# A change to a kernel

A Trainium2 kernel in raw Bass. Each change is traced through the code before it is run; then its result is given, and at the end why.

## The inputs

The reference program's inputs, by name, type and shape:

~~~text
x: float32 [32, 128, 2048]
cond_128: float32 [32, 128]
fside_S_0: float32 [128]
L0_cond_weight: float32 [128, 32, 9]
L0_cond_c_weight: float32 [128, 128]
L1_cond_W0: float32 [128, 128]
L1_cond_b0: float32 [128]
L1_cond_W1: float32 [128, 128]
L1_cond_b1: float32 [128]
L1_cond_W2: float32 [128, 8]
L1_cond_b2: float32 [8]
L1_cond_weight: float32 [8, 128, 128, 1]
L1_cond_bias_k: float32 [8, 128]
L2_cond_W0: float32 [128, 128]
L2_cond_b0: float32 [128]
L2_cond_W1: float32 [128, 128]
L2_cond_b1: float32 [128]
L2_cond_W2: float32 [128, 8]
L2_cond_b2: float32 [8]
L2_cond_weight: float32 [8, 128, 128, 1]
L2_cond_bias_k: float32 [8, 128]
L3_cond_weight: float32 [128, 32, 9]
L3_cond_c_weight: float32 [128, 128]
~~~

## The kernel

This version passes the check below. Parts that the changes do not touch are left out, as marked.

~~~python
from contextlib import ExitStack
import concourse.bass as bass
from concourse import mybir
F32 = mybir.dt.float32
F32R = mybir.dt.float32r
ALU = mybir.AluOpType
ACT = mybir.ActivationFunctionType
AX = mybir.AxisListType
N, C, L = 32, 128, 2048
G = 4
GC = C // G
TAPS, PAD = 9, 4
PH = C // GC
S = L // PH
SHIFTS = TAPS + PH - 1
TURNS = 3 * SHIFTS
K = 8
D = 128
DMA = 16
RELAY = G * DMA
ATT = 2 * K
BIAS = 2 * G + 1
def conditioned_residual_kernel(nc, x, cond, side, conv0_w, ctx0_w, mix1, mix2, conv3_w, ctx3_w, out):
    ctx = ExitStack()
    with ctx:
        def sb(name, shape, dt=F32):
            return ctx.enter_context(nc.sbuf_tensor(name, shape, dt))
# ... lines 28 to 34 stand in the diff
        y_lo = sb("y_lo", [C, G, S], F32R)
        z_hi = sb("z_hi", [C, PH, S + 2], F32R)
        z_lo = sb("z_lo", [C, PH, S + 2], F32R)
        out_taps = sb("out_taps", [C, G, S])
        out_planes = sb("out_planes", [C, PH, S])
        out_sb = [sb(f"out_sb{i}", [C, L]) for i in range(2)]
        taps_hi = [sb(f"taps_hi{l}", [C, SHIFTS, C], F32R) for l in range(2)]
        taps_lo = [sb(f"taps_lo{l}", [C, SHIFTS, C], F32R) for l in range(2)]
        mix1_w = sb("mix1_w", [C, K, C])
        mix2_wT = sb("mix2_wT", [C, K, C])
# ... lines 45 to 51 left out
        att_tab = sb("att_tab", [C, N, ATT])
        agg = sb("agg", [C, 2, N])
        bias_tab = sb("bias_tab", [C, N, BIAS])
        ident = sb("ident", [C, C])
# ... lines 56 to 61 stand in the diff
        repeat = [o0[0:GC, 736 + C * l:736 + C * l + C] for l in range(2)]
        mixed_terms = o0[:, 1024:1024 + N * K].rearrange("c (n k) -> c n k", k=K)
# ... lines 64 to 79 stand in the diff
        att = [soft[:, 16 + K * l:16 + K * l + K] for l in range(2)]
        att_max = [soft[:, 32 + l:33 + l] for l in range(2)]
        att_sum = [soft[:, 34 + l:35 + l] for l in range(2)]
        att_inv = [soft[:, 36 + l:37 + l] for l in range(2)]
        attT_sb = sb("attT_sb", [K, 2, N])
        spread = sb("spread", [N, N, 2 * K])
        ps = ctx.enter_context(nc.psum_tensor("ps", [C, 8, 512], F32))
        conv_w_in = [sem(f"conv_w_in{l}") for l in range(2)]
        ctx_w_in = [sem(f"ctx_w_in{l}") for l in range(2)]
        cond_arrived = sem("cond_arrived")
        side_in = sem("side_in")
        repeat_done = sem("repeat_done")
# ... lines 92 to 98 stand in the diff
        mix1_arrived = sem("mix1_arrived")
        mix2_arrived = sem("mix2_arrived")
        ident_step = sem("ident_step")
# ... lines 102 to 116 stand in the diff
        hidden_done = sem("hidden_done")
        logits_psum = sem("logits_psum")
        max_done = sem("max_done")
        exp_done = sem("exp_done")
# ... lines 121 to 125 left out
        att_tab_done = sem("att_tab_done")
        agg_psum = sem("agg_psum")
        agg_done = sem("agg_done")
        mixed_psum = sem("mixed_psum")
        mixed_step = sem("mixed_step")
        mix2T_psum = sem("mix2T_psum")
# ... lines 132 to 141 stand in the diff
        y_hi_done = sem("y_hi_done")
        y_lo_done = sem("y_lo_done")
        mats_step = sem("mats_step")
        prod_done = sem("prod_done")
        prod_summed = sem("prod_summed")
        prod_hi_done = sem("prod_hi_done")
        prod_lo_done = sem("prod_lo_done")
# ... lines 149 to 161 left out
        def wait(eng, s, value):
            if not isinstance(value, int) or value > 0:
                eng.wait_ge(s, value)
        class Step:
            def __init__(self, half, parity):
                self.half, self.parity, self.i = half, parity, 2 * half + parity
            def has(self, d):
                return not isinstance(self.half, int) or 0 <= self.i + d < N
            def at(self, i):
                return isinstance(self.half, int) and self.i == i
            def par(self, d):
                return (self.parity + d) % 2
            def pair(self, d):
                return self.half + (self.parity + d) // 2
        LOOP = (1, (N - 4) // 2)
        ALL = [Step(i // 2, i % 2) for i in range(N + 1)]
# ... lines 178 to 198 stand in the diff
                sp.wait_ge(out_act, 2 * (b + 1))
                sp.wait_ge(out_dve, 2 * (b + 1))
                wait(sp, out_woven, b)
# ... lines 202 to 204 left out
            def store(t, d):
                b = t.i + d
                sp.wait_ge(out_woven, b + 1)
                sp.dma_start(out[b], out_sb[t.par(d)][:, :]).then_inc(out_stored[t.par(d)], DMA)
            def spread_mix_w(t, d):
                b = t.i + d
                sp.wait_ge(prod_hi_done, b + 1)
                sp.wait_ge(prod_lo_done, b + 1)
                wait(sp, mix_done, PH * (b - 1))
                for p in range(PH):
                    sp.dma_start(mix_w[t.par(d)][rows(p), :, :, :].rearrange("o g h z -> o g (h z)").bitcast(F32),
                                 prod[:, :, :].rearrange("m h z -> m (h z)").bitcast(F32))\
                      .then_inc(mix_w_spread[t.par(d)], DMA)
# ... lines 218 to 241 stand in the diff
                if g < 2:
                    sp.wait_ge(out_act, 2 * b + g + 1)
                else:
                    sp.wait_ge(out_dve, 2 * b + g - 1)
                if g == 0:
                    sp.wait_ge(out_woven, b)
                sp.dma_start(out_planes[rows(g), :, :], out_taps[:, g, :])\
                  .then_inc(last_relaid[g], DMA)
            for h in range(2):
                sp.wait_ge(last_woven[h], 1)
                sp.dma_start(out[b, :, h * L // 2:(h + 1) * L // 2], out_sb[b % 2][:, h * L // 2:(h + 1) * L // 2])\
                  .then_inc(out_stored[b % 2], DMA)
            sp.wait_ge(out_stored[0], DMA * (N // 2))
# ... lines 255 to 267 stand in the diff
                wait(pool, out_stored[t.par(d)], DMA * t.pair(d))
# ... lines 269 to 276 stand in the diff
            pool.wait_ge(ident_step, 1)
# ... lines 278 to 303 stand in the diff
        @block.scalar
# ... lines 305 to 313 stand in the diff
                    act.wait_ge(conv0_done, G * b + g + 1)
                    act.activation(y_hi[:, g, :], ps[:, bank(t, 0) + g, :], ACT.Identity,
                                   bias=bias_tab[:, b, g:g + 1]).then_inc(y_hi_done, 1)
            def high_z(t):
                b = t.i
                if t.at(0):
                    act.wait_ge(bias_tab_done, 3)
                for h in range(2):
                    act.wait_ge(mix_done, PH * b + 2 * h + 2)
                    k = bank(t, 0) + 2 * h
                    act.activation(z_hi[:, 2 * h:2 * h + 2, 1:S + 1], ps[:, k:k + 2, :], ACT.Identity,
                                   bias=bias_tab[:, b, 2 * G:BIAS]).then_inc(z_hi_done, 1)
            def evac_out(t, d):
                b = t.i + d
                wait(act, out_relaid, RELAY * b)
                for g in range(2):
                    act.wait_ge(conv3_done, G * b + g + 1)
                    act.activation(out_taps[:, g, :], ps[:, bank(t, d) + g, :], ACT.Identity,
                                   bias=bias_tab[:, b, G + g:G + g + 1]).then_inc(out_act, 1)
            def weave_last(h):
                s = slice(0, S // 2)
                act.activation(out_sb[1][:, 0:L // 2].rearrange("c (s p) -> c p s", p=PH), out_planes[:, :, s],
# ... lines 336 to 406 stand in the diff
            act.wait_ge(out_stored[1], DMA * (N // 2 - 1))
            weave_last(0)
        @block.vector
        def _(dve):
# ... lines 411 to 417 stand in the diff
                for g in range(G):
                    dve.wait_ge(y_hi_done, G * b + g + 1)
                    dve.scalar_tensor_tensor(out=y_lo[:, g, :], in0=ps[:, bank(t, 0) + g, :],
                                             scalar=bias_tab[:, b, g:g + 1],
                                             in1=y_hi[:, g, :].bitcast(F32), op0=ALU.add, op1=ALU.subtract)\
                       .then_inc(y_lo_done, 1)
            def low_z(t):
                b = t.i
                for h in range(2):
                    dve.wait_ge(z_hi_done, 2 * b + h + 1)
                    k = bank(t, 0) + 2 * h
                    dve.scalar_tensor_tensor(out=z_lo[:, 2 * h:2 * h + 2, 1:S + 1], in0=ps[:, k:k + 2, :],
                                             scalar=bias_tab[:, b, 2 * G:BIAS],
                                             in1=z_hi[:, 2 * h:2 * h + 2, 1:S + 1].bitcast(F32),
                                             op0=ALU.add, op1=ALU.subtract).then_inc(z_lo_done, 1)
            def evac_out(t, d):
                b = t.i + d
                wait(dve, out_relaid, RELAY * b)
                for g in range(2, G):
                    dve.wait_ge(conv3_done, G * b + g + 1)
                    dve.tensor_scalar(out_taps[:, g, :], ps[:, bank(t, d) + g, :],
                                      bias_tab[:, b, G + g:G + g + 1], None, ALU.add).then_inc(out_dve, 1)
            def mix_matrices(t, d):
# ... lines 441 to 446 stand in the diff
                            dve.wait_ge(mats_step, 2 * K * b + 2 * (k - 1) + l + 1)
                        inputs = [w[:, k, :], (src if k else ident)[:, :]]
                        o = dst[:, :]
                        if l == 0 and k == K - 1:
                            inputs = [a.rearrange("m (g o) -> m g o", g=G) for a in inputs]
                            o = o.rearrange("m (o g) -> m g o", g=G)
                        dve.scalar_tensor_tensor(out=o, in0=inputs[0], scalar=att_tab[:, b, K * l + k:K * l + k + 1],
                                                 in1=inputs[1], op0=ALU.mult, op1=ALU.add).then_inc(mats_step, 1)
            def split_product(t, d):
                b = t.i + d
                dve.wait_ge(prod_done, G * (b + 1))
                wait(dve, mix_w_spread[t.par(d - 1)], RELAY * (t.pair(d - 1) + 1) if not (t.at(-d)) else 0)
                at = prod_at(t, d)
                dve.tensor_reduce(out=prod_sum[:, :], in_=at.rearrange("m r z -> m z r"), axis=AX.X, op=ALU.add)\
                   .then_inc(prod_summed, 1)
                dve.wait_ge(prod_summed, b + 1)
                dve.tensor_copy(prod[:, 0, :], prod_sum[:, :]).then_inc(prod_hi_done, 1)
                dve.wait_ge(prod_hi_done, b + 1)
# ... lines 465 to 483 stand in the diff
                dve.tensor_copy(bias_tab[:, :, G * l:G * l + G],
# ... lines 485 to 533 stand in the diff
                dve.wait_ge(att_step, 2 * l + 1)
                dve.tensor_scalar(att[l], att_exp[l], att_inv[l], None, ALU.mult).then_inc(att_step, 1)
            dve.wait_ge(att_step, 4)
            dve.tensor_tensor(out=spread[:, :, :],
# ... lines 538 to 566 stand in the diff
            for l in range(2):
# ... lines 568 to 577 stand in the diff
            dve.wait_ge(out_stored[1], DMA * (N // 2 - 1))
            dve.tensor_copy(out_sb[1][:, L // 2:L].rearrange("c (s p) -> c p s", p=PH), out_planes[:, :, S // 2:S])\
               .then_inc(last_woven[1], 1)
        @block.tensor
# ... lines 582 to 589 stand in the diff
                        if n == TURNS - 1:
                            tile.then_inc(done, 1)
# ... lines 592 to 601 stand in the diff
                    pe.wait_ge(z_lo_done, 2 * (b + 1))
                conv_turns(bank(t, d), 1, z_hi, z_lo, conv3_done, turns)
            def product(t, d):
# ... lines 605 to 611 stand in the diff
                    for r in range(G):
                        pe.matmul(at[:, r, :], mat1[rows(r), :], mat2T[rows(r), :], start=True, stop=True)\
                          .then_inc(prod_done, 1)
            def mix(t):
# ... lines 616 to 622 stand in the diff
                    for h, a in ((0, y_hi), (0, y_lo), (1, y_hi)):
                        for p in range(PH):
                            tile = pe.matmul(ps[:, bank(t, 0) + p, :], w[rows(p), g, h, :], a[rows(p), g, :],
                                             start=(n == 0), stop=(n == 3 * G - 1))
                            if n == 3 * G - 1:
                                tile.then_inc(mix_done, 1)
# ... lines 629 to 665 stand in the diff
                pe.wait_ge(repeat_done, 2)
                pe.wait_ge(side_steps_done, 1)
                for l in range(2):
                    pe.matmul(ps[:, 7, 256 + 128 * l:384 + 128 * l], repeat[l],
                              side_steps.rearrange("o g n -> o (g n)"), start=True, stop=False)
                    for g in range(G):
                        o = ps[:, 7, 256 + 128 * l + N * g:256 + 128 * l + N * g + N]
                        last = pe.matmul(o, ctx_rep[l][:, 128 * g:128 * g + 128], condT, start=False,
                                         stop=(g == G - 1))
                last.then_inc(bias_psum, 1)
            def hidden(m):
                pe.wait_ge(hidden_w_in[m], 2 * DMA)
                if m == 0:
                    pe.wait_ge(condT_done, 1)
                else:
                    pe.wait_ge(hidden_done, 2)
                for l in range(2):
                    at = 64 + 32 * (2 * m + l)
                    last = pe.matmul(ps[:, 6, at:at + 32], mlp_w[l][m], condT if m == 0 else hid[l][0],
                                     start=True, stop=True)
                last.then_inc(hidden_psum, 1)
            def logits():
                pe.wait_ge(hidden_done, 4)
                pe.wait_ge(key_w_in, 2 * DMA)
                pe.wait_ge(key_b_in, 2 * DMA)
                for l in range(2):
                    o = ps[0:N, 6, 192 + K * l:192 + K * l + K]
# ... lines 693 to 738 stand in the diff
            for t in ALL[2 * LOOP[1]:]:
                one(t)
# ... lines 741 to 763 left out
~~~

## The check

Each version is built for the chip and then run in the instruction-level simulator with its race detector on. The run must end, and the outputs must be finite and agree with the reference within bounds. A version can fail by a data race, a semaphore race, a deadlock, NaN or inf, wrong values, a read of memory that it has not written, or a refusal by the build. The simulator fills memory that was never written with NaN and refuses most reads of bytes that still belong to an earlier tile.

## Change 1, to the kernel above

~~~diff
--- before.py
+++ after.py
@@ -28,7 +28,6 @@
         def sem(name):
             return ctx.enter_context(nc.semaphore(name))
         x_in = [sb(f"x_in{i}", [C, L]) for i in range(2)]
-        x_planes = sb("x_planes", [C, PH, S])
         x_hi = [sb(f"x_hi{i}", [C, PH, S + 2], F32R) for i in range(2)]
         x_lo = [sb(f"x_lo{i}", [C, PH, S + 2], F32R) for i in range(2)]
         y_hi = sb("y_hi", [C, G, S], F32R)
@@ -56,6 +55,9 @@
         fold = sb("fold", [C, GC])
         ones = sb("ones", [GC, C])
         o0, o1 = out_sb[0], out_sb[1]
+        mlp_col = sb("mlp_col", [C, N + 4])
+        condT = mlp_col[:, 0:N]
+        taps_raw = [sb(f"taps_raw{l}", [C, TAPS, GC]) for l in range(2)]
         conv_in = [o0[:, 288 * l:288 * l + GC * TAPS].rearrange("o (c k) -> o c k", k=TAPS) for l in range(2)]
         side_groups = o0[0:G, 576:576 + GC]
         side_steps = o0[0:GC, 608:608 + G * N].rearrange("o (g n) -> o g n", g=G)
@@ -64,16 +66,15 @@
         mixed_sum = o0[:, 1280:1280 + N]
         ctx_rep = [o1[:, 512 * l:512 * l + 512] for l in range(2)]
         mlp_w = [[o1[:, 1024 + 256 * l + 128 * m:1152 + 256 * l + 128 * m] for m in range(2)] for l in range(2)]
-        mlp_b = [[o1[:, 1536 + 2 * l + m:1537 + 2 * l + m] for m in range(2)] for l in range(2)]
+        mlp_rows = out_planes[0:4, 0, 160:288]
+        mlp_b = [[mlp_col[:, N + 2 * l + m:N + 2 * l + m + 1] for m in range(2)] for l in range(2)]
         key_w = [o1[:, 1544 + K * l:1544 + K * l + K] for l in range(2)]
         key_b = [o1[0:1, 1560 + K * l:1560 + K * l + K] for l in range(2)]
         bias_k = [o1[0:K, 1576 + 128 * l:1704 + 128 * l] for l in range(2)]
         hid = [[o1[:, 1832 + 32 * (2 * l + m):1864 + 32 * (2 * l + m)] for m in range(2)] for l in range(2)]
         op = out_planes[:, :, :].rearrange("c p s -> c (p s)")
-        blocks = op[:, 0:TAPS * C].rearrange("o (t m) -> o t m", t=TAPS)
-        ctx_in = [op[:, 1152 + 128 * l:1280 + 128 * l] for l in range(2)]
-        condT = op[:, 1408:1408 + N]
-        cond_in = op[0:N, 1440:1568]
+        ctx_in = [op[:, 288 + 128 * l:416 + 128 * l] for l in range(2)]
+        cond_in = op[0:N, 0:128]
         mix2_in = out_taps[:, 0:G // 2, :].rearrange("o g (k i) -> o (g k) i", i=C)
         soft = sb("soft", [N, 64])
         att_exp = [soft[:, K * l:K * l + K] for l in range(2)]
@@ -92,7 +93,6 @@
         sideT_psum = sem("sideT_psum")
         side_steps_done = sem("side_steps_done")
         hidden_w_in = [sem(f"hidden_w_in{m}") for m in range(2)]
-        hidden_b_in = sem("hidden_b_in")
         key_w_in = sem("key_w_in")
         key_b_in = sem("key_b_in")
         bias_k_in = sem("bias_k_in")
@@ -102,15 +102,16 @@
         bias_tab_zeroed = sem("bias_tab_zeroed")
         fold_done = sem("fold_done")
         taps_zeroed = sem("taps_zeroed")
-        blocks_step = sem("blocks_step")
-        taps_psum = sem("taps_psum")
+        taps_raw_step = [sem(f"taps_raw_step{l}") for l in range(2)]
         taps_hi_done = [sem(f"taps_hi_done{l}") for l in range(2)]
         taps_lo_done = [sem(f"taps_lo_done{l}") for l in range(2)]
+        mlp_rows_in = sem("mlp_rows_in")
         condT_psum = sem("condT_psum")
         condT_done = sem("condT_done")
         ctxT_psum = sem("ctxT_psum")
         ctx_rep_done = sem("ctx_rep_done")
         gelu_tables = sem("gelu_tables")
+        exp_tables = sem("exp_tables")
         bias_psum = sem("bias_psum")
         bias_tab_done = sem("bias_tab_done")
         hidden_psum = sem("hidden_psum")
@@ -132,10 +133,8 @@
         mix2T_done = sem("mix2T_done")
         halo_done = sem("halo_done")
         x0_halves = [sem(f"x0_half{h}") for h in range(2)]
-        x0_planed = sem("x0_planed")
         x0_high = sem("x0_high")
         x_loaded = [sem(f"x_loaded{i}") for i in range(2)]
-        x_planed = sem("x_planed")
         x_hi_done = sem("x_hi_done")
         x_lo_done = sem("x_lo_done")
         conv0_done = sem("conv0_done")
@@ -178,21 +177,23 @@
         def bank(t, d):
             return G * t.par(d)
         def prod_at(t, d):
-            if t.at(-d) or t.at(1 - d):
+            if t.at(-d):
                 return ps[:, 6:7, 384:512]
             return ps[:, bank(t, d - 1):bank(t, d - 1) + G, 0:C]
+        def planes(buf, s):
+            return buf[:, PH * s.start:PH * s.stop].rearrange("c (s p) -> c p s", p=PH)
+        def half(h):
+            return slice(h * S // 2, (h + 1) * S // 2)
         def phase_columns(w, l, p):
             view = w[l][:, p:p + TAPS, :]
             return view[:, :, GC * p:GC * p + GC] if l == 0 else view[:, :, p:C:PH]
         def rows(r):
             return slice(GC * r, GC * r + GC)
-        def blocks_seen(l):
-            return (2 + G) if l == 0 else 2 * (2 + G) - 1
         @block.sync
         def _(sp):
             def load_x(t, d):
                 b = t.i + d
-                sp.wait_ge(x_planed, b - 1)
+                wait(sp, x_lo_done, b - 1)
                 sp.dma_start(x_in[t.par(d)][:, :], x[b]).then_inc(x_loaded[t.par(d)], DMA)
             def relay_out(t, d):
                 b = t.i + d
@@ -218,24 +219,27 @@
             def one(t):
                 if t.has(-2) and not t.at(N + 1):
                     relay_out(t, -2)
-                if t.has(4):
-                    load_x(t, 4)
                 if t.has(-2) and not t.at(N + 1):
                     store(t, -2)
                 if t.has(1):
                     spread_mix_w(t, 1)
+                if t.has(4):
+                    load_x(t, 4)
             sp.dma_start(conv_in[0], conv0_w).then_inc(conv_w_in[0], DMA)
             for h in range(2):
                 sp.dma_start(x_in[0][:, h * L // 2:(h + 1) * L // 2], x[0, :, h * L // 2:(h + 1) * L // 2])\
                   .then_inc(x0_halves[h], DMA)
+            sp.dma_start(conv_in[1], conv3_w).then_inc(conv_w_in[1], DMA)
+            sp.dma_start(x_in[1][:, :], x[1]).then_inc(x_loaded[1], DMA)
             sp.dma_start(mix2_in, mix2[6].rearrange("k o i -> o k i")).then_inc(mix2_arrived, DMA)
-            sp.dma_start(x_in[1][:, :], x[1]).then_inc(x_loaded[1], DMA)
             sp.dma_start(mix1_w[:, :, :], mix1[6].rearrange("k o i -> o k i")).then_inc(mix1_arrived, DMA)
             zero = Step(0, 0)
             load_x(zero, 2)
+            spread_mix_w(zero, 0)
+            spread_mix_w(zero, 1)
             load_x(zero, 3)
-            spread_mix_w(zero, 0)
-            for t in ALL:
+            load_x(zero, 4)
+            for t in ALL[1:]:
                 one(t)
             b = N - 1
             for g in range(G):
@@ -255,13 +259,6 @@
             sp.wait_ge(out_stored[1], DMA * (N // 2 + 1))
         @block.gpsimd
         def _(pool):
-            def plane_x(t, d):
-                b = t.i + d
-                pool.wait_ge(x_loaded[t.par(d)], DMA * (t.pair(d) + t.par(d)))
-                pool.wait_ge(x_lo_done, b)
-                pool.wait_ge(x_hi_done, b)
-                pool.tensor_copy(x_planes[:, :, :], x_in[t.par(d)][:, :].rearrange("c (s p) -> c p s", p=PH))\
-                    .then_inc(x_planed, 1)
             def weave_out(t, d):
                 b = t.i + d
                 pool.wait_ge(out_relaid, RELAY * (b + 1))
@@ -269,8 +266,6 @@
                 pool.tensor_copy(out_sb[t.par(d)][:, :].rearrange("c (s p) -> c p s", p=PH), out_planes[:, :, :])\
                     .then_inc(out_woven, 1)
             def one(t):
-                if t.has(2):
-                    plane_x(t, 2)
                 if t.has(-2) and not t.at(N + 1):
                     weave_out(t, -2)
             pool.memset(ident[:, :], 0.0).then_inc(ident_step, 1)
@@ -278,26 +273,27 @@
             pool.affine_select(out=ident[:, :], in_=ident[:, :], compare_op=ALU.not_equal, fill=1.0, base=0,
                                pattern=[[-1, C]], channel_multiplier=1).then_inc(ident_step, 1)
             pool.memset(ones[:, :], 1.0).then_inc(ident_step, 1)
-            for l, m in enumerate((mix1, mix2)):
-                pool.dma_start(mlp_b[l][0], m[1].rearrange("(c a) -> c a", a=1)).then_inc(hidden_b_in, DMA)
-                pool.dma_start(mlp_b[l][1], m[3].rearrange("(c a) -> c a", a=1)).then_inc(hidden_b_in, DMA)
-            for w in (taps_hi[0], taps_lo[0], taps_hi[1], taps_lo[1]):
-                pool.memset(w[:, 0:PH - 1, :].bitcast(F32), 0.0).then_inc(taps_zeroed, 1)
-                pool.memset(w[:, TAPS:SHIFTS, :].bitcast(F32), 0.0).then_inc(taps_zeroed, 1)
-            for buf in x_hi + x_lo + [z_hi, z_lo]:
-                pool.memset(buf[:, :, 0:S + 2:S + 1].bitcast(F32), 0.0).then_inc(halo_done, 1)
-            pool.memset(bias_tab[:, :, :], 0.0).then_inc(bias_tab_zeroed, 1)
+            pool.memset(fold[:, :], 0.0).then_inc(fold_done, 1)
+            for g in range(G):
+                pool.wait_ge(fold_done, g + 1)
+                pool.affine_select(out=fold[:, :], in_=fold[:, :], compare_op=ALU.not_equal, fill=1.0, base=-GC * g,
+                                   pattern=[[-1, GC]], channel_multiplier=1).then_inc(fold_done, 1)
+            for l in range(2):
+                for w in (taps_hi[l], taps_lo[l]):
+                    pool.memset(w[:, 0:PH - 1, :].bitcast(F32), 0.0).then_inc(taps_zeroed, 1)
+                    pool.memset(w[:, TAPS:SHIFTS, :].bitcast(F32), 0.0).then_inc(taps_zeroed, 1)
+                if l == 0:
+                    for buf in x_hi + x_lo + [z_hi, z_lo]:
+                        pool.memset(buf[:, :, 0:S + 2:S + 1].bitcast(F32), 0.0).then_inc(halo_done, 1)
             pool.wait_ge(ident_step, 2)
             unit = ident[0:GC, 0:GC]
             pool.tensor_copy(repeat[0].rearrange("r (p o) -> r p o", p=PH),
                              unit.rearrange("r (a o) -> r a o", a=1).to_broadcast([GC, PH, GC])).then_inc(repeat_done, 1)
             pool.tensor_copy(repeat[1].rearrange("r (o p) -> r o p", p=PH),
                              unit.rearrange("r (o a) -> r o a", a=1).to_broadcast([GC, GC, PH])).then_inc(repeat_done, 1)
-            for l, m in enumerate((mix1, mix2)):
-                pool.dma_start(key_b[l], m[5].rearrange("(a k) -> a k", a=1)).then_inc(key_b_in, DMA)
+            pool.memset(bias_tab[:, :, :], 0.0).then_inc(bias_tab_zeroed, 1)
             for l, m in enumerate((mix1, mix2)):
                 pool.dma_start(bias_k[l], m[7]).then_inc(bias_k_in, DMA)
-            plane_x(Step(0, 0), 1)
             for t in ALL:
                 one(t)
         HALOS = 6
@@ -305,9 +301,9 @@
         def _(act):
             def high_x(t, d):
                 b, p = t.i + d, t.par(d)
-                act.wait_ge(x_planed, b + 1)
+                act.wait_ge(x_loaded[p], DMA * (t.pair(d) + p))
                 wait(act, conv0_done, G * (b - 1))
-                act.activation(x_hi[p][:, :, 1:S + 1], x_planes[:, :, :], ACT.Copy).then_inc(x_hi_done, 1)
+                act.activation(x_hi[p][:, :, 1:S + 1], planes(x_in[p], slice(0, S)), ACT.Copy).then_inc(x_hi_done, 1)
             def high_y(t):
                 b = t.i
                 for g in range(G):
@@ -336,71 +332,80 @@
                                ACT.Copy).then_inc(last_woven[h], 1)
             def taps_high(l, p):
                 act.wait_ge(taps_zeroed, 4 * (l + 1))
-                act.wait_ge(taps_psum, l + 1)
-                act.activation(phase_columns(taps_hi, l, p),
-                               ps[:, 4, 0:TAPS * GC].rearrange("c (t o) -> c t o", t=TAPS), ACT.Copy)\
+                act.wait_ge(taps_raw_step[l], 2)
+                act.activation(phase_columns(taps_hi, l, p), taps_raw[l][:, :, :], ACT.Copy)\
                    .then_inc(taps_hi_done[l], 1)
             def gelus(m):
                 act.wait_ge(hidden_psum, m + 1)
-                act.wait_ge(hidden_b_in, 4 * DMA)
                 for l in range(2):
                     act.activation(hid[l][m], ps[:, 6, 64 + 32 * (2 * m + l):96 + 32 * (2 * m + l)], ACT.Gelu,
                                    bias=mlp_b[l][m]).then_inc(hidden_done, 1)
             def mix2_transposed(h):
                 act.wait_ge(mix2T_psum, h + 1)
-                act.activation(mix2_wT[:, 4 * h:4 * h + 4, :].rearrange("i k o -> i (k o)"), ps[:, 4 + h, :],
+                act.activation(mix2_wT[:, 4 * h:4 * h + 4, :].rearrange("i k o -> i (k o)"), ps[:, 4, :],
                                ACT.Copy).then_inc(mix2T_done, 1)
             def one(t):
-                if t.has(0) and not t.at(0):
+                if t.has(0) and not t.at(1):
                     high_y(t)
-                if t.has(2):
+                if t.has(2) and not t.at(1):
                     high_x(t, 2)
                 if t.has(-1):
                     evac_out(t, -1)
+                if t.at(1):
+                    high_x(t, 2)
                 if t.has(0):
                     high_z(t)
             act.dma_start(cond_in, cond).then_inc(cond_arrived, DMA)
+            for l, m in enumerate((mix1, mix2)):
+                for n in range(2):
+                    act.dma_start(mlp_rows[2 * l + n:2 * l + n + 1, :], m[1 + 2 * n].rearrange("(a c) -> a c", a=1))\
+                       .then_inc(mlp_rows_in, DMA)
+            for l, m in enumerate((mix1, mix2)):
+                act.dma_start(mlp_w[l][0], m[0]).then_inc(hidden_w_in[0], DMA)
             act.wait_ge(ident_step, 3)
             act.activation(soft[0:1, 40:41], ones[0:1, 0:1], ACT.Gelu).then_inc(gelu_tables, 1)
-            act.dma_start(mlp_w[0][0], mix1[0]).then_inc(hidden_w_in[0], DMA)
-            act.dma_start(mlp_w[1][0], mix2[0]).then_inc(hidden_w_in[0], DMA)
-            act.dma_start(mlp_w[0][1], mix1[2]).then_inc(hidden_w_in[1], DMA)
-            act.dma_start(mlp_w[1][1], mix2[2]).then_inc(hidden_w_in[1], DMA)
-            act.dma_start(ctx_in[0], ctx0_w).then_inc(ctx_w_in[0], DMA)
-            act.dma_start(ctx_in[1], ctx3_w).then_inc(ctx_w_in[1], DMA)
-            act.dma_start(side_groups, side.rearrange("(g o) -> g o", g=G)).then_inc(side_in, DMA)
+            for l, m in enumerate((mix1, mix2)):
+                act.dma_start(mlp_w[l][1], m[2]).then_inc(hidden_w_in[1], DMA)
+            for p in range(PH):
+                taps_high(0, p)
             for l, m in enumerate((mix1, mix2)):
                 act.dma_start(key_w[l], m[4]).then_inc(key_w_in, DMA)
-            act.dma_start(conv_in[1], conv3_w).then_inc(conv_w_in[1], DMA)
+                act.dma_start(key_b[l], m[5].rearrange("(a k) -> a k", a=1)).then_inc(key_b_in, DMA)
+            def high_x0(h):
+                act.wait_ge(x0_halves[h], DMA)
+                act.activation(x_hi[0][:, :, 1 + half(h).start:1 + half(h).stop], planes(x_in[0], half(h)), ACT.Copy)\
+                   .then_inc((x0_high, x_hi_done)[h], 1)
+            act.wait_ge(halo_done, HALOS)
+            high_x0(0)
+            act.dma_start(side_groups, side.rearrange("(g o) -> g o", g=G)).then_inc(side_in, DMA)
+            for l, w in enumerate((ctx0_w, ctx3_w)):
+                act.dma_start(ctx_in[l], w).then_inc(ctx_w_in[l], DMA)
+            high_x0(1)
+            gelus(0)
             for p in range(PH):
-                taps_high(0, p)
-            gelus(0)
-            act.wait_ge(halo_done, HALOS)
-            for h in range(2):
-                act.wait_ge((x0_planed, x_planed)[h], 1)
-                s = slice(h * S // 2, (h + 1) * S // 2)
-                act.activation(x_hi[0][:, :, 1 + s.start:1 + s.stop], x_planes[:, :, s], ACT.Copy)\
-                   .then_inc((x0_high, x_hi_done)[h], 1)
+                taps_high(1, p)
             gelus(1)
+            act.activation(soft[0:1, 41:42], ones[0:1, 0:1], ACT.Exp).then_inc(exp_tables, 1)
+            act.wait_ge(max_done, 2)
+            for l in range(2):
+                act.activation(att_exp[l], ps[0:N, 6, 192 + K * l:192 + K * l + K], ACT.Exp,
+                               bias=att_max[l], accum_out=att_sum[l]).then_inc(exp_done, 1)
             act.wait_ge(ctxT_psum, 2)
             for l in range(2):
                 rep = ctx_rep[l].rearrange(("d (g q o) -> d g q o", "d (g o q) -> d g q o")[l], g=G, q=PH)
                 for q in range(PH):
                     act.activation(rep[:, :, q, :], ps[:, 7, 128 * l:128 * l + 128].rearrange("d (g o) -> d g o", g=G),
                                    ACT.Copy).then_inc(ctx_rep_done, 1)
-            act.wait_ge(max_done, 2)
-            for l in range(2):
-                act.activation(att_exp[l], ps[0:N, 6, 192 + K * l:192 + K * l + K], ACT.Exp,
-                               bias=att_max[l], accum_out=att_sum[l]).then_inc(exp_done, 1)
-            act.wait_ge(bias_tab_done, 2)
-            zero = Step(0, 0)
-            high_y(zero)
             mix2_transposed(0)
             mix2_transposed(1)
+            zero = Step(0, 0)
             high_x(zero, 1)
-            for p in range(PH):
-                taps_high(1, p)
-            for t in ALL:
+            act.wait_ge(bias_tab_done, 2)
+            high_y(zero)
+            high_z(zero)
+            high_y(Step(0, 1))
+            high_x(zero, 2)
+            for t in ALL[1:]:
                 one(t)
             for g in range(G):
                 act.wait_ge(last_relaid[g], DMA)
@@ -411,7 +416,7 @@
             def low_x(t, d):
                 b, p = t.i + d, t.par(d)
                 dve.wait_ge(x_hi_done, b + 1)
-                dve.tensor_tensor(out=x_lo[p][:, :, 1:S + 1], in0=x_planes[:, :, :],
+                dve.tensor_tensor(out=x_lo[p][:, :, 1:S + 1], in0=planes(x_in[p], slice(0, S)),
                                   in1=x_hi[p][:, :, 1:S + 1].bitcast(F32), op=ALU.subtract).then_inc(x_lo_done, 1)
             def low_y(t):
                 b = t.i
@@ -441,6 +446,8 @@
                 b = t.i + d
                 wait(dve, prod_done, G * b)
                 for k in range(K):
+                    if b == 0:
+                        dve.wait_ge(mix2T_done, 1 + k // 4)
                     for l, (w, mat, acc) in enumerate(((mix1_w, mat1, acc1), (mix2_wT, mat2T, acc2))):
                         src, dst = (acc, mat) if k % 2 else (mat, acc)
                         if k:
@@ -465,19 +472,16 @@
                 dve.tensor_tensor(out=prod[:, 1, :], in0=prod_sum[:, :], in1=prod[:, 0, :].bitcast(F32),
                                   op=ALU.subtract)\
                    .then_inc(prod_lo_done, 1)
-            def tap_blocks(l):
+            def turn_taps(l):
                 dve.wait_ge(conv_w_in[l], DMA)
-                wait(dve, taps_psum, l)
-                for g in range(G):
-                    dve.tensor_copy(blocks[rows(g), :, rows(g)], conv_in[l][rows(g), :, :].rearrange("o c t -> o t c"))\
-                       .then_inc(blocks_step, 1)
-                dve.wait_ge(blocks_step, blocks_seen(l) - 1)
-                dve.tensor_tensor(out=blocks[:, PAD, :], in0=blocks[:, PAD, :], in1=ident[:, :], op=ALU.add)\
-                   .then_inc(blocks_step, 1)
+                dve.transpose(taps_raw[l][:, :, :], conv_in[l].rearrange("o c t -> o t c")).then_inc(taps_raw_step[l], 1)
+                dve.wait_ge(fold_done, 1 + G)
+                dve.wait_ge(taps_raw_step[l], 1)
+                dve.tensor_tensor(out=taps_raw[l][:, PAD, :], in0=taps_raw[l][:, PAD, :], in1=fold[:, :], op=ALU.add)\
+                   .then_inc(taps_raw_step[l], 1)
             def taps_low(l, p):
-                dve.wait_ge(taps_hi_done[l], PH)
-                dve.tensor_tensor(out=phase_columns(taps_lo, l, p),
-                                  in0=ps[:, 4, 0:TAPS * GC].rearrange("c (t o) -> c t o", t=TAPS),
+                dve.wait_ge(taps_hi_done[l], p + 1)
+                dve.tensor_tensor(out=phase_columns(taps_lo, l, p), in0=taps_raw[l][:, :, :],
                                   in1=phase_columns(taps_hi, l, p).bitcast(F32), op=ALU.subtract)\
                    .then_inc(taps_lo_done[l], 1)
             def bias_table(l):
@@ -485,49 +489,52 @@
                                 ps[:, 7, 256 + 128 * l:384 + 128 * l].rearrange("c (g n) -> c n g", g=G))\
                    .then_inc(bias_tab_done, 1)
             def one(t):
+                if t.at(1):
+                    low_y(t)
                 if t.has(1):
                     mix_matrices(t, 1)
-                if not t.at(0) and t.has(0):
+                if t.has(0) and not t.at(1):
                     low_y(t)
                 if t.has(1):
                     split_product(t, 1)
-                if t.has(2):
+                if t.has(2) and not t.at(1):
                     low_x(t, 2)
                 if t.has(-1):
                     evac_out(t, -1)
+                if t.at(1):
+                    low_x(t, 1)
                 if t.has(0):
                     low_z(t)
+                if t.at(1):
+                    low_x(t, 2)
+            def low_x0(h):
+                dve.wait_ge(halo_done, HALOS)
+                dve.wait_ge((x0_high, x_hi_done)[h], 1)
+                s = slice(1 + half(h).start, 1 + half(h).stop)
+                last = dve.tensor_tensor(out=x_lo[0][:, :, s], in0=planes(x_in[0], half(h)),
+                                         in1=x_hi[0][:, :, s].bitcast(F32), op=ALU.subtract)
+                if h == 1:
+                    last.then_inc(x_lo_done, 1)
             zero = Step(0, 0)
-            dve.memset(blocks, 0.0).then_inc(blocks_step, 1)
-            dve.wait_ge(ident_step, 2)
-            for g in range(G):
-                dve.tensor_copy(fold[rows(g), :], ident[rows(g), rows(g)]).then_inc(fold_done, 1)
-            dve.wait_ge(blocks_step, 1)
-            tap_blocks(0)
-            dve.wait_ge(condT_psum, 1)
-            dve.tensor_copy(condT, ps[:, 6, 0:N]).then_inc(condT_done, 1)
-            for h in range(2):
-                dve.wait_ge(x0_halves[h], DMA)
-                dve.tensor_copy(x_planes[:, :, h * S // 2:(h + 1) * S // 2],
-                                x_in[0][:, h * L // 2:(h + 1) * L // 2].rearrange("c (s p) -> c p s", p=PH))\
-                   .then_inc((x0_planed, x_planed)[h], 1)
+            turn_taps(0)
+            dve.wait_ge(taps_zeroed, 4)
             for p in range(PH):
                 taps_low(0, p)
-            dve.wait_ge(halo_done, HALOS)
-            dve.wait_ge(x_planed, 1)
-            for h in range(2):
-                dve.wait_ge((x0_high, x_hi_done)[h], 1)
-                s = slice(h * S // 2, (h + 1) * S // 2)
-                half = dve.tensor_tensor(out=x_lo[0][:, :, 1 + s.start:1 + s.stop], in0=x_planes[:, :, s],
-                                         in1=x_hi[0][:, :, 1 + s.start:1 + s.stop].bitcast(F32), op=ALU.subtract)
-            half.then_inc(x_lo_done, 1)
+            dve.wait_ge(condT_psum, 2)
+            dve.tensor_copy(mlp_col[:, :], ps[:, 6, 0:N + 4]).then_inc(condT_done, 1)
+            low_x0(0)
+            turn_taps(1)
+            low_x0(1)
+            dve.wait_ge(taps_zeroed, 8)
+            for p in range(PH):
+                taps_low(1, p)
+            dve.wait_ge(logits_psum, 1)
+            for l in range(2):
+                dve.tensor_reduce(out=att_max[l], in_=ps[0:N, 6, 192 + K * l:192 + K * l + K], axis=AX.X, op=ALU.max,
+                                  negate=True).then_inc(max_done, 1)
             dve.wait_ge(sideT_psum, 1)
             dve.tensor_copy(side_steps, ps[0:GC, 5, 0:G].rearrange("o (g a) -> o g a", a=1)
                             .to_broadcast([GC, G, N])).then_inc(side_steps_done, 1)
-            dve.wait_ge(logits_psum, 1)
-            for l in range(2):
-                dve.tensor_reduce(out=att_max[l], in_=ps[0:N, 6, 192 + K * l:192 + K * l + K], axis=AX.X, op=ALU.max,
-                                  negate=True).then_inc(max_done, 1)
             for l in range(2):
                 dve.wait_ge(exp_done, l + 1)
                 dve.reciprocal(att_inv[l], att_sum[l]).then_inc(att_step, 1)
@@ -538,29 +545,24 @@
                               in0=soft[:, 16:32].rearrange("n (a k) -> n a k", a=1).to_broadcast([N, N, 2 * K]),
                               in1=ident[0:N, 0:N].rearrange("n (m a) -> n m a", a=1).to_broadcast([N, N, 2 * K]),
                               op=ALU.mult).then_inc(spread_done, 1)
-            dve.wait_ge(bias_psum, 1)
-            dve.wait_ge(bias_tab_zeroed, 1)
-            bias_table(0)
-            bias_table(1)
             dve.wait_ge(attT_psum, 1)
             dve.tensor_copy(attT_sb[:, :, :], ps[0:K, 6, 256:320].rearrange("k (l n) -> k l n", l=2))\
                .then_inc(attT_done, 1)
             dve.wait_ge(att_tab_psum, 1)
             dve.tensor_copy(att_tab[:, :, :], ps[:, 5, :].rearrange("c (n k) -> c n k", n=N)).then_inc(att_tab_done, 1)
-            low_y(zero)
             dve.wait_ge(att_tab_done, 1)
             dve.wait_ge(mix1_arrived, DMA)
-            dve.wait_ge(mix2T_done, 2)
             mix_matrices(zero, 0)
             dve.wait_ge(agg_psum, 1)
             dve.tensor_copy(agg[:, :, :], ps[:, 6, 320:384].rearrange("c (l n) -> c l n", l=2)).then_inc(agg_done, 1)
+            dve.wait_ge(bias_psum, 1)
+            dve.wait_ge(bias_tab_zeroed, 1)
+            bias_table(0)
+            bias_table(1)
+            dve.wait_ge(mixed_psum, 1)
+            dve.tensor_tensor(out=mixed_terms, in0=ps[:, 4, 0:N * K].rearrange("c (k n) -> c n k", k=K),
+                              in1=att_tab[:, :, K:2 * K], op=ALU.mult).then_inc(mixed_step, 1)
             split_product(zero, 0)
-            dve.wait_ge(x_planed, 2)
-            low_x(zero, 1)
-            tap_blocks(1)
-            dve.wait_ge(mixed_psum, 1)
-            dve.tensor_tensor(out=mixed_terms, in0=ps[:, 7, 0:N * K].rearrange("c (k n) -> c n k", k=K),
-                              in1=att_tab[:, :, K:2 * K], op=ALU.mult).then_inc(mixed_step, 1)
             dve.wait_ge(mixed_step, 1)
             dve.tensor_reduce(out=mixed_sum, in_=mixed_terms, axis=AX.X, op=ALU.add).then_inc(mixed_step, 1)
             dve.wait_ge(agg_done, 1)
@@ -568,10 +570,13 @@
                 dve.wait_ge(mixed_step, 2 + l)
                 dve.tensor_tensor(out=mixed_sum if l == 0 else bias_tab[:, 0:N, 2 * G], in0=mixed_sum,
                                   in1=agg[:, l, :], op=ALU.add).then_inc(mixed_step if l == 0 else bias_tab_done, 1)
-            for p in range(PH):
-                taps_low(1, p)
+            mix_matrices(zero, 1)
             dve.wait_ge(bias_tab_done, 3)
-            for t in ALL:
+            low_y(zero)
+            split_product(zero, 1)
+            low_x(zero, 1)
+            low_z(zero)
+            for t in ALL[1:]:
                 one(t)
             for g in range(G):
                 dve.wait_ge(last_relaid[g], DMA)
@@ -582,8 +587,8 @@
         def _(pe):
             def conv_turns(first_bank, l, hi, lo, done, turns):
                 for n in turns:
-                    d, k = n // 3, n % 3
-                    w, a = ((taps_hi[l], hi), (taps_hi[l], lo), (taps_lo[l], hi))[k]
+                    k, d = n // SHIFTS, n % SHIFTS
+                    w, a = ((taps_hi[l], hi), (taps_lo[l], hi), (taps_hi[l], lo))[k]
                     for g in range(G):
                         tile = pe.matmul(ps[:, first_bank + g, :], w[rows(g), d, :],
                                          a[rows(g), d % PH, d // PH:d // PH + S], start=(n == 0), stop=(n == TURNS - 1))
@@ -592,10 +597,14 @@
             def conv0(t, turns=range(TURNS)):
                 b = t.i
                 if turns[0] == 0:
-                    pe.wait_ge(x_lo_done, b + 1)
+                    pe.wait_ge(x_hi_done, b + 1)
                     wait(pe, out_act, 2 * (b - 1))
                     wait(pe, out_dve, 2 * (b - 1))
-                conv_turns(bank(t, 0), 0, x_hi[t.par(0)], x_lo[t.par(0)], conv0_done, turns)
+                for low in (False, True):
+                    part = [n for n in turns if (n >= 2 * SHIFTS) == low]
+                    if low and part and part[0] == 2 * SHIFTS:
+                        pe.wait_ge(x_lo_done, b + 1)
+                    conv_turns(bank(t, 0), 0, x_hi[t.par(0)], x_lo[t.par(0)], conv0_done, part)
             def conv3(t, d, turns=range(TURNS)):
                 b = t.i + d
                 if turns[0] == 0:
@@ -605,7 +614,7 @@
                 b = t.i + d
                 pe.wait_ge(mats_step, 2 * K * (b + 1))
                 at = prod_at(t, d)
-                if t.at(-d) or t.at(1 - d):
+                if t.at(-d):
                     pe.matmul(at[:, 0, :], mat1[:, :], mat2T[:, :], start=True, stop=True).then_inc(prod_done, G)
                 else:
                     pe.wait_ge(y_lo_done, G * b)
@@ -616,7 +625,7 @@
                 b, w = t.i, mix_w[t.par(0)]
                 pe.wait_ge(y_lo_done, G * (b + 1))
                 pe.wait_ge(mix_w_spread[t.par(0)], RELAY * (t.half + 1))
-                if t.has(1) and not t.at(0):
+                if t.has(1):
                     pe.wait_ge(prod_summed, b + 2)
                 n = 0
                 for g in range(G):
@@ -629,37 +638,28 @@
                         n += 1
             MID = TURNS // 2
             def one(t):
-                if t.has(0) and not t.at(0):
+                mid = TURNS - 4 if t.at(1) else MID
+                if t.has(0) and not t.at(1):
                     conv0(t)
                 if t.has(-1):
-                    conv3(t, -1, range(MID))
-                if t.has(1) and not t.at(0):
+                    conv3(t, -1, range(mid))
+                if t.has(1):
                     product(t, 1)
                 if t.has(-1):
-                    conv3(t, -1, range(MID, TURNS))
+                    conv3(t, -1, range(mid, TURNS))
                 if t.has(0):
                     mix(t)
-                if t.at(0):
-                    product(t, 1)
-                    pe.wait_ge(prod_lo_done, 2)
-                    pe.wait_ge(taps_lo_done[1], PH)
-                    pe.wait_ge(bias_tab_done, 3)
-            def tap_matmuls(l):
-                pe.wait_ge(blocks_step, blocks_seen(l))
-                pe.wait_ge(fold_done, G)
-                for k in range(TAPS):
-                    last = pe.matmul(ps[:, 4, GC * k:GC * k + GC], blocks[:, k, :], fold[:, :], start=True, stop=True)
-                last.then_inc(taps_psum, 1)
             def mix2_transposes(h):
                 pe.wait_ge(mix2_arrived, DMA)
+                wait(pe, mix2T_done, h)
                 for k in range(4):
-                    last = pe.transpose(ps[:, 4 + h, 128 * k:128 * k + 128], mix2_in[:, 4 * h + k, :], ident[:, :])
+                    last = pe.transpose(ps[:, 4, 128 * k:128 * k + 128], mix2_in[:, 4 * h + k, :], ident[:, :])
                 last.then_inc(mix2T_psum, 1)
             def mixed_bias():
                 pe.wait_ge(agg_done, 1)
-                pe.wait_ge(bias_tab_done, 2)
+                pe.wait_ge(mix2T_done, 2)
                 for k in range(K):
-                    last = pe.matmul(ps[:, 7, N * k:N * k + N], mix2_wT[:, k, :], agg[:, 0, :], start=True, stop=True)
+                    last = pe.matmul(ps[:, 4, N * k:N * k + N], mix2_wT[:, k, :], agg[:, 0, :], start=True, stop=True)
                 last.then_inc(mixed_psum, 1)
             def conv_biases():
                 pe.wait_ge(ctx_rep_done, 2 * PH)
@@ -693,46 +693,59 @@
                     pe.matmul(o, hid[l][1], key_w[l], start=True, stop=False)
                     last = pe.matmul(o, ones[0:1, 0:N], key_b[l], start=False, stop=True)
                 last.then_inc(logits_psum, 1)
-            zero = Step(0, 0)
+            zero, first = Step(0, 0), Step(0, 1)
             pe.wait_ge(ident_step, 3)
             pe.wait_ge(cond_arrived, DMA)
             pe.transpose(ps[:, 6, 0:N], cond_in, ident[0:N, 0:N]).then_inc(condT_psum, 1)
-            tap_matmuls(0)
+            pe.wait_ge(mlp_rows_in, 4 * DMA)
+            pe.transpose(ps[:, 6, N:N + 4], mlp_rows, ident[0:4, 0:4]).then_inc(condT_psum, 1)
             hidden(0)
+            pe.wait_ge(taps_hi_done[0], PH)
+            conv0(zero, range(4))
+            hidden(1)
+            conv0(zero, range(4, 9))
+            logits()
             pe.wait_ge(side_in, DMA)
             pe.transpose(ps[0:GC, 5, 0:G], side_groups, ident[0:G, 0:G]).then_inc(sideT_psum, 1)
             for l in range(2):
                 pe.wait_ge(ctx_w_in[l], DMA)
                 pe.transpose(ps[:, 7, 128 * l:128 * l + 128], ctx_in[l], ident[:, :]).then_inc(ctxT_psum, 1)
-            hidden(1)
-            logits()
+            conv0(zero, range(9, SHIFTS))
             pe.wait_ge(taps_lo_done[0], PH)
-            conv0(zero, range(MID))
-            conv_biases()
+            conv0(zero, range(SHIFTS, 16))
+            mix2_transposes(0)
             pe.wait_ge(att_step, 4)
             for l in range(2):
                 last = pe.transpose(ps[0:K, 6, 256 + N * l:256 + N * l + N], att[l], ident[0:N, 0:N])
             last.then_inc(attT_psum, 1)
             pe.wait_ge(spread_done, 1)
+            pe.wait_ge(side_steps_done, 1)
             pe.matmul(ps[:, 5, :], ones[0:N, :], spread[:, :, :].rearrange("n m k -> n (m k)"), start=True, stop=True)\
               .then_inc(att_tab_psum, 1)
-            conv0(zero, range(MID, TURNS))
-            mix2_transposes(0)
-            pe.wait_ge(att_tab_done, 1)
+            conv0(zero, range(16, 20))
             mix2_transposes(1)
+            conv0(zero, range(20, 24))
             pe.wait_ge(attT_done, 1)
             pe.wait_ge(bias_k_in, 2 * DMA)
             for l in range(2):
                 last = pe.matmul(ps[:, 6, 320 + N * l:320 + N * l + N], bias_k[l], attT_sb[:, l, :], start=True,
                                  stop=True)
             last.then_inc(agg_psum, 1)
-            pe.wait_ge(mix2T_done, 2)
-            pe.wait_ge(agg_done, 1)
+            conv_biases()
+            conv0(zero, range(24, 32))
+            mixed_bias()
             product(zero, 0)
-            mixed_bias()
-            tap_matmuls(1)
-            for t in ALL[:2 * LOOP[0]]:
-                one(t)
+            conv0(zero, range(32, TURNS))
+            pe.wait_ge(bias_tab_done, 2)
+            pe.wait_ge(mixed_step, 1)
+            pe.wait_ge(prod_summed, 1)
+            conv0(first, range(20))
+            product(zero, 1)
+            conv0(first, range(20, 2 * SHIFTS))
+            mix(zero)
+            conv0(first, range(2 * SHIFTS, TURNS))
+            pe.wait_ge(taps_lo_done[1], PH)
+            one(first)
             with pe.Fori(LOOP[0], LOOP[1]) as half:
                 one(Step(half, 0))
                 one(Step(half, 1))
~~~

### Trace

1. Hunks in order:
- `x_planes` goes. `mlp_col` [128,36] and `taps_raw` x2 arrive. `mlp_rows`, `cond_in` and `ctx_in` move within `out_planes`; `condT` moves to `mlp_col`.
- Semaphores: `blocks_step`, `taps_psum`, `x_planed`, `x0_planed`, `hidden_b_in` go; `taps_raw_step`, `mlp_rows_in`, `exp_tables` arrive.
- `prod_at` uses bank 6 for b=0 only. New `planes`, `half`.
- SP: `load_x` waits on `x_lo_done`; spreads and loads are reordered.
- Pool: `plane_x` goes, `fold` is built, the memsets regroup, DMAs leave.
- ACT: reads `x_in` directly, new startup order, mix2 through bank 4.
- DVE: `turn_taps`, `low_x0`, a new first round.
- PE: taps order by `n // SHIFTS`, split waits, conv0 of b=0 and b=1 interleaved with setup.

2. Space: 8 KiB per partition leaves, about 2.4 KiB arrives, so no sum is needed. In `out_planes`, cond is 0:128, `mlp_rows` 160:288 and ctx 288:544. These are disjoint.

3. Do the transposed taps mean the same? `dve.transpose(taps_raw[l][:, :, :], conv_in[l].rearrange("o c t -> o t c"))` takes nine 32-column blocks per 32-partition group. The Trainium skill (VectorE, three transpose paths) says this engine transposes independent 32x32 blocks. So row 32g+c, tap t, column o holds w[32g+o, c, t], which is the grouped layout that `phase_columns` wants. Sizes 128 and 288 are multiples of 32, SBUF to SBUF. `fold` has 1 where p - 32g - j = 0; `fold_done` reaches 1+4 = 5, the value waited on. The add at PAD waits `taps_raw_step[l]` 1, and ACT waits 2. Whether the builder takes the 3-D operand is the remaining doubt; nothing printed forbids it.

4. Do the taps meet their memsets? Pool increments `taps_zeroed` four times for l=0, then four for l=1. ACT waits 4(l+1); DVE waits 4 and 8. `taps_low` p waits p+1 of `taps_hi_done`, exactly the copy it subtracts.

5. Who writes the MLP biases? Row 2l+n receives `m[1 + 2 * n]`; PE waits `mlp_rows_in` 64 and transposes into bank 6 columns 32:36. DVE waits `condT_psum` 2 and copies 36 columns. `mlp_b[l][m]` is column N+2l+m, the same index. `gelus` lost `hidden_b_in`, but `hidden_psum` follows PE's wait on `condT_done`, so the order holds.

6. DVE lost `dve.wait_ge(ident_step, 2)`. It still reads `ident` in `spread` and `mix_matrices`. PE waits `ident_step` 3 before `condT_psum`, and DVE waits `condT_psum` 2 first. That path orders it.

7. x buffers. b=1: `x_loaded[1]` wait is 16*(0+1)=16. b=2: parity 0, pair 1, wait 16, the first whole load on that semaphore, since b=0 uses `x0_halves`. b=3: 32. `load_x` b=2 waits `x_lo_done` 1, b=4 waits 3; both mean buffer b-2 was read by DVE, and DVE's read follows ACT's through `x_hi_done`. `x_hi` b=2 waits `conv0_done` 4. The last load, b=31, waits 30, so x 29 is consumed. Increments of a later load cannot meet an older wait.

8. PE turn order: k=n//12; 0..11 hi*hi, 12..23 lo taps, 24..35 low x. PE waits `taps_lo_done[0]` before 12, and `part[0] == 2 * SHIFTS` fires at 24, so `range(24, 32)` waits `x_lo_done` 1. Empty parts issue nothing. In the loop, a full range splits 0..23 and 24..35; start is n=0 and stop n=35 as before.

9. PSUM in the setup.
- Bank 6: condT read before `hidden(0)` (`condT_done`); hidden(1) waits `hidden_done` 2; logits waits 4; attT waits `att_step` 4, after exp; agg waits `attT_done`; product 0 follows `mixed_bias`, which waits `agg_done`.
- Bank 4: second transposes wait `mix2T_done` 1; mixed waits 2.
- Bank 5: the att_tab matmul waits `side_steps_done`.
- Bank 7: `conv_biases` waits `ctx_rep_done` 8.

The Trainium skill (PSUM) makes two engines in one bank and quadrant a collision; each handoff above is a wait.

10. Does `conv0(first)` on banks 4-7 hit pending readers? PE waits `bias_tab_done` 2 (bank 7), `mixed_step` 1 (bank 4) and `prod_summed` 1 (bank 6). Bank 5 was copied by DVE before `mixed_step`. All four are free.

11. `product(zero, 1)` now writes banks 0-3. It waits `y_lo_done` 4, so both y reads are over. `split_product(zero, 1)` waits `prod_done` 8 = 4+4. `mix(zero)` waits `prod_summed` 2 before reusing banks 0-3. `prod` is rewritten only after `mix_w_spread[0]` 64.

12. Is there a cycle at startup? ACT: taps 0, x0, gelus 0, taps 1, gelus 1, exp, ctx_rep, mix2, x1, y0. DVE: taps 0, condT, low x0 half, `turn_taps(1)`, low, logits. ACT's gelus 0 needs PE `hidden(0)`, which needs `condT_done`, whose predecessors need only ACT's taps 0. PE's first conv turns need `x_hi_done` 1, before gelus 0 in ACT. DVE's `mix_matrices(zero, 0)` needs `mix2T_done` 2; PE issues those transposes after att_tab, which DVE has already fed. PE's `mixed_bias` needs `agg_done`, placed before DVE's `bias_psum` wait. It closes.

13. Second round. ACT `high_z(zero)` needs `mix(zero)`, needing SP's spread 0, which follows `load_x(zero, 2)` on `x_lo_done` 1. PE turns 24..35 of b=1 need `x_lo_done` 2; DVE's `low_x(zero, 1)` needs ACT's `high_x(zero, 1)`, done before `high_y(zero)`. `high_y(Step(0, 1))` rewrites `y_hi` after `conv0_done` 5, whose matmul is behind `mix(zero)` on PE; the Trainium skill (TensorE) states that matmuls complete in program order.

14. Trip t=1: DVE does low_y, matrices b=2 (`prod_done` 8), split b=2 (`prod_done` 12), evac 0, low_x b=2, low_z, low_x b=3. ACT does evac 0, high_x b=3 (load from SP's `load_x(zero, 3)`), high_z. SP's `load_x(zero, 4)` needs `x_lo_done` 3, which needs no later spread; spread b=2 follows. A middle trip t=10: SP spread 11, then load 14 on `x_lo_done` 13, supplied by DVE in trip 10. By t=31, `has(1)` and `has(2)` have ended the producers and consumers that they guard.

15. Weighing: no unordered access, no cycle and no unwritten read appears. The riskiest new access is banks 4-7 taken by `conv0(first)` while setup readers finish; `pe.wait_ge(mixed_step, 1)` with its two neighbours closes it. The residual risk is the build's view of the 3-D transpose. The forecast is a pass.

Verdict before the run: it passes the check (chance of passing: 82 in 100).

### Result

The version passed the check. It also gave the right result on a Trainium2 chip.

## Why change 1 passed

A near version failed with a data race:

~~~text
RaceCondition: Single-core race (core 0)
READ(bias_tab) without proper synchronization with prior op WRITE(bias_tab) which is Pool instruction #30, but this READ is only synchronized with Pool instructions through #29.
Prior Instruction I-676 :  PL Memset out=[dt.float32@bias_tab_set:[[288, 128], [1, 288]]] mode=Const constant=0  update:S[bias_tab_zeroed]++1
Current Instruction I-845 : ACT Activation wait:S[conv0_done]>=1 out=[dt.float32r@y_hi_set:[[2048, 128], [1, 512]]] in=[dt.float32@ps_set:[[4096, 128], [1, 512]], dt.float32@bias_tab_set:[[288, 128], [1, 1]], 1, 0] func=ActivationFunctionType.Identity  update:S[y_hi_done]++1
~~~

From that version to this one:

~~~diff
--- before.py
+++ after.py
@@ -401,4 +401,5 @@
             zero = Step(0, 0)
             high_x(zero, 1)
+            act.wait_ge(bias_tab_done, 2)
             high_y(zero)
             high_z(zero)
~~~

The easiest place to break is ACT's first read of `bias_tab`. The change moves `pool.memset(bias_tab[:, :, :], 0.0)` behind the repeat copies on Pool. It also moves DVE's two `bias_table` copies behind `mix_matrices(zero, 0)` and the `agg` copy. ACT reads the table in `high_y(zero)` as `bias=bias_tab[:, b, g:g + 1]`.

`high_y` itself waits only on `conv0_done`. PE raises that after its last conv0 turn, and no PE wait before that turn names the finished table: `pe.wait_ge(bias_tab_done, 2)` stands after `conv0(zero, range(32, TURNS))`.

`act.wait_ge(bias_tab_done, 2)` closes it. DVE waits `bias_tab_zeroed` 1 before the two copies, and each copy increments `bias_tab_done`, so the memset and both copies precede the read. Column 8 needs count 3, which `high_z` waits for at step 0.

The near version lacks just that line. Its message names ACT I-845, with `wait:S[conv0_done]>=1`, against Pool memset I-676, instruction #30, when ACT was synchronized only through #29. The rule comes from the message; that engines synchronize only through semaphores is also in the Trainium skill (the big picture). By the code, the same read was unordered against DVE's table copies too; the message does not name that pair.

The trace in hindsight. The outcome was right, but the trace never tested the deciding line: no step quotes ACT's `act.wait_ge(bias_tab_done, 2)` or asks when `bias_tab` is written before `high_y(zero)`. Step 10 uses that count only for PE and bank 7, and step 15 names banks 4-7 as the riskiest access.

Step 12 is false in "PE issues those transposes after att_tab": `mix2_transposes(0)` is issued before attT, and only `mix2_transposes(1)` comes after att_tab. Its finding of no cycle stands. Step 1 is loose in saying that `mlp_rows` moves within `out_planes`: the diff adds it there as a new view, and nothing rests on that.

Step 3 left open whether the builder takes the 3-D `dve.transpose`; the build and the run settle that it does.

To carry over. When a startup is reordered over several engines, check for each table that every reading engine waits on a semaphore raised after the last write to the columns it reads, since a wait for the other operand, here `conv0_done`, may say nothing about the table.
